# A change to a kernel

A Trainium2 kernel in raw Bass for eight cores. Each change is traced through the code before it is run; then its result is given, and at the end why.

## The inputs

From the reference program:

~~~python
kernel_name = 'mk_seq_postln_d4_jaxref_r8_7d17a3'
~~~

The reference program's inputs, by name, type and shape, before any split over the cores:

~~~text
L0_attn_x: float32 [16, 256, 128]
L0_attn_Wq: float32 [128, 128]
L0_attn_bq: float32 [128]
L0_attn_Wdown: float32 [128, 32]
L0_attn_bdown: float32 [32]
L0_attn_Wup: float32 [32, 256]
L0_attn_bup: float32 [256]
L0_attn_Wout: float32 [128, 128]
L0_attn_bout: float32 [128]
L0_ffn_wg1: float32 [128, 32]
L0_ffn_bg1: float32 [32]
L0_ffn_wg2: float32 [32, 8]
L0_ffn_w_in: float32 [8, 128, 256]
L0_ffn_w_out: float32 [8, 256, 128]
L1_attn_w_down_q: float32 [64, 128]
L1_attn_w_down_kv: float32 [64, 128]
L1_attn_w_up_q: float32 [1024, 64]
L1_attn_w_up_k: float32 [1024, 64]
L1_attn_w_up_v: float32 [1024, 64]
L1_attn_w_out: float32 [128, 1024]
L1_attn_ln_scale: float32 [128]
L1_attn_ln_bias: float32 [128]
L1_ffn_g_shared: float32 [128]
L1_ffn_W1_s: float32 [2, 128, 512]
L1_ffn_b1_s: float32 [2, 512]
L1_ffn_W2_s: float32 [2, 512, 128]
L1_ffn_b2_s: float32 [2, 128]
L1_ffn_g_routed: float32 [128]
L1_ffn_W1_r: float32 [8, 128, 512]
L1_ffn_b1_r: float32 [8, 512]
L1_ffn_W2_r: float32 [8, 512, 128]
L1_ffn_b2_r: float32 [8, 128]
L1_ffn_centroids: float32 [128, 8]
L2_attn_in_proj_w: float32 [512, 128]
L2_attn_conv_w: float32 [256, 4]
L2_attn_conv_b: float32 [256]
L2_attn_x_proj_w: float32 [40, 256]
L2_attn_dt_proj_w: float32 [256, 8]
L2_attn_dt_proj_b: float32 [256]
L2_attn_A_log: float32 [256, 16]
L2_attn_D: float32 [256]
L2_attn_out_proj_w: float32 [128, 256]
L2_ffn_shared_w1: float32 [512, 128]
L2_ffn_shared_w2: float32 [128, 512]
L2_ffn_experts_w1: float32 [8, 512, 128]
L2_ffn_experts_w2: float32 [8, 128, 512]
L2_ffn_gate_w: float32 [8, 128]
L3_attn_Wq: float32 [128, 128]
L3_attn_bq: float32 [128]
L3_attn_Wk: float32 [128, 128]
L3_attn_bk: float32 [128]
L3_attn_Wv: float32 [128, 128]
L3_attn_bv: float32 [128]
L3_attn_Wo: float32 [128, 128]
L3_attn_bo: float32 [128]
L3_ffn_w_gate: float32 [352, 128]
L3_ffn_w_up: float32 [352, 128]
L3_ffn_w_down: float32 [128, 352]
~~~

## The kernel

This version passes the check below. Parts that the changes do not touch are left out, as marked.

~~~python
from collections import namedtuple
from contextlib import ExitStack
import concourse.bass as bass
from concourse import mybir
F32, F32R, BF16 = mybir.dt.float32, mybir.dt.float32r, mybir.dt.bfloat16
ALU = mybir.AluOpType
ACT = mybir.ActivationFunctionType
AX = mybir.AxisListType
P = 128
NCORES = 8
SEQS, T, D = 16, 256, 128
S = SEQS // NCORES
NTOK = S * T
# ... lines 14 to 19 stand in the diff
class Room(ExitStack):
    def __init__(self, nc, tag, side):
        super().__init__()
        self.nc, self.tag, self.side = nc, tag, side
    def __call__(self, name, shape, dt=F32):
        return self.enter_context(self.nc.sbuf_tensor(f"{self.tag}_{name}", shape, dt, side=self.side))
class Chain:
    def __init__(self, eng, sem):
        self.eng, self.sem, self.k = eng, sem, 0
    def __call__(self, ins):
        self.k += 1
        ins.then_inc(self.sem, 1)
        self.eng.wait_ge(self.sem, self.k)
# ... lines 33 to 36 left out
class Tail:
    def __init__(self, prog, room, s, out_ps, turn_ps, gain=1):
        self.nc, self.prog, self.s, self.out_ps, self.turn_ps, self.gain = prog.nc, prog, s, out_ps, turn_ps, gain
        self.x = prog.X[:, s * KC:(s + 1) * KC, :]
        self.cols = slice(s * T, (s + 1) * T)
        def sem(name):
            return prog.semaphore(f"{room.tag}_{name}{s}")
        self.st, self.mv = room(f"stats{s}", [P, KC, 6]), room(f"meanvar{s}", [P, KC, 2])
        self.ve, self.rs = room(f"var{s}", [P, KC]), room(f"rstd{s}", [P, KC])
        self.y_ps, self.ve_done, self.rs_done, self.x_done = (sem("out_ready"), sem("var_ready"), sem("rstd_ready"),
                                                             sem("x_ready"))
        self.xt_ps, self.xh_kept = sem("xT_ready"), sem("xh_kept")
    def pe_residual(self):
        scaled = self.prog.idF if self.gain == 1 else self.prog.id2
# ... lines 51 to 68 left out
    def act(self, act):
        act.wait_ge(self.xt_ps, 1)
        act.activation(self.prog.XH[:, self.cols], self.turn_ps, ACT.Copy).then_inc(self.xh_kept, 1)
    def pe(self, pe):
        pe.wait_ge(self.x_done, 1)
# ... lines 74 to 79 stand in the diff
        self.group_sems = []
    def build(self):
        nc = self.nc
        with ExitStack() as c:
            self.X = c.enter_context(nc.sbuf_tensor("X", [P, NTILE, D], F32))
            self.XH = c.enter_context(nc.sbuf_tensor("XH", [P, NTOK], F32R))
            self.XL = c.enter_context(nc.sbuf_tensor("XL", [P, NTOK], F32R))
            self.idF = c.enter_context(nc.sbuf_tensor("idF", [P, P], F32))
# ... lines 88 to 93 stand in the diff
            def room(tag, side):
                return c.enter_context(Room(nc, tag, side))
            a0_room = room("a0", "right")
            a0_setup, a0 = self.head_attention(a0_room)
            a1_room, f0_room = room("a1", "left"), room("f0", "left")
            (a1_setup, a1_late_setup), a1 = self.latent_attention(a1_room)
            f0_setup, f0 = self.mixture(f0_room, "mlp", ACT.Gelu, 0, 2, turned=False)
            self.run(a0(self.load_x(a0_setup)), f0_setup, a1_setup, a1_late_setup)
# ... lines 102 to 106 left out
            self.run(a1(), f1_setup)
            a1_room.close()
            m2_room = room("m2", "left")
            m2_setups, m2 = self.selective_scan(m2_room)
            self.run(f1(), *m2_setups)
            f1_room.close()
            f2_room = room("f2", "right")
            f2_setup, f2 = self.mixture(f2_room, "logits", ACT.Silu, 1, 4, high_by="vector")
# ... lines 115 to 125 stand in the diff
    def run(self, main, *setups):
        nc = self.nc
        def ahead(engine):
            def programs(eng, parts=slice(None)):
                for setup in setups[parts]:
                    setup[Engines._fields.index(engine)](eng)
            return programs
        with nc.Block() as block:
            @block.sync
            def _(sp):
                main.sync(sp, ahead("sync"))
            @block.gpsimd
            def _(pool):
                main.gpsimd(pool, ahead("gpsimd"))
            @block.scalar
            def _(act):
                main.scalar(act, ahead("scalar"))
            @block.tensor
            def _(pe):
                main.tensor(pe, ahead("tensor"))
            @block.vector
            def _(dve):
                main.vector(dve, ahead("vector"))
        nc.clear_and_free_semaphores(self.group_sems)
        nc.all_engine_barrier()
        self.group_sems = []
    def keep_running(self, bank, n):
        for _ in range(n):
            self.nc.tensor.matmul(bank[:, 0:T], self.still[:, 0:P], self.still[:], start=True, stop=True)
# ... lines 155 to 157 left out
    def norm_stats(self, link, y, st, mv, ve, n, eps):
        v = self.nc.vector
        for t in range(n):
            ins = v.bn_stats(st[:, t, :], y[:, t, :])
# ... lines 162 to 164 left out
        for t in range(n):
            ins = v.bn_aggr(mv[:, t, :], st[:, t, :])
# ... lines 167 to 169 left out
    def load_x(self, first):
        nc, I = self.nc, self.ins
        xt_loaded, self.still_set = self.semaphore("xt_loaded"), self.semaphore("still_set")
# ... lines 173 to 182 left out
        def gpsimd(pool):
            pool.memset(self.still[:], 0.0).then_inc(self.still_set, 1)
            pool.memset(self.mhalf[:], -0.5)
            first.gpsimd(pool)
# ... lines 187 to 191 left out
        def vector(dve):
            first.vector(dve, 0)
            dve.wait_ge(self.x_high, 1)
            dve.tensor_tensor(self.XL[:], xt_in, self.XH[:].bitcast(F32), ALU.subtract).then_inc(self.x_low, 1)
            first.vector(dve, 1)
        return Engines(sync, gpsimd, scalar, first.tensor, vector)
    def head_attention(self, sb):
        nc, I, ps = self.nc, self.ins, self.ps
        H, DH, DL = 16, 8, 32
        SCALE = 1.0 / float(DH) ** 0.5
        def sem(name):
            return self.semaphore("a0_" + name)
        def both(make, name, *a):
            return [make(f"{name}{s}", *a) for s in range(S)]
        NW = 2 * D + DL
        NU = 3 * D
        w_in, up_in = sb("w_in", [P, NW]), sb("up_in", [DL, NU])
# ... lines 209 to 212 left out
        w_loaded, up_loaded, tables_loaded, loaded = (sem("weights_loaded"), sem("raising_loaded"), sem("tables_loaded"),
# ... lines 214 to 222 left out
        def setup_scalar(act, part):
            if part == 0:
                act.dma_start(w_in[:], I["a0_w"]).then_inc(w_loaded, 16)
            else:
                act.wait_ge(up_loaded, 16)
                act.activation(uh[:], up_in[:], ACT.Copy).then_inc(up_high, 1)
        def setup_vector(dve, part):
            if part == 0:
                dve.wait_ge(w_loaded, 16)
                dve.tensor_copy(wh[:], w_in[:]).then_inc(w_high, 1)
                dve.wait_ge(w_high, 1)
                dve.tensor_tensor(wl[:], w_in[:], wh[:].bitcast(F32), ALU.subtract).then_inc(w_low, 1)
            else:
                dve.wait_ge(up_high, 1)
                dve.tensor_tensor(ul[:], up_in[:], uh[:].bitcast(F32), ALU.subtract).then_inc(up_low, 1)
        setup = Engines(setup_sync, idle, setup_scalar, idle, setup_vector)
        def main(load):
            lat_h, lat_l = both(sb, "lat_h", [DL, T], F32R), both(sb, "lat_l", [DL, T], F32R)
            rope_t, qkv = both(sb, "rope_t", [P, 4, T]), both(sb, "qkv", [P, 3, T])
            ktok, qtok = sb("ktok", [P, NTILE, D]), sb("qtok", [P, H, DH])
# ... lines 243 to 249 stand in the diff
            vtok = [bD[n // KC][:, n % KC * P:(n % KC + 1) * P] for n in range(NTILE)]
            score = [bA[0][:, H * H:], bC[0][:, H * H:], bA[1][:, H * H:], bB[0][:, 0:H * H]]
            BY_POOL = NTILE - 1
            SUMMED_BY_PE, BLENT_BY_PE = (0, 1, 3), (0, 2)
            SHIFTED = (2, 0, 1, 3)
            q_ps, lat_ps, k_ps, v_ps = both(sem, "q_ready"), both(sem, "latent_ready"), both(sem, "k_ready"), both(sem, "v_projected")
            lat_split, lat_half = both(sem, "latent_split"), both(sem, "latent_high")
            products, qk_done = both(sem, "rope_products"), both(sem, "qk_ready")
            tok_ps, tok_kept, v_done = sem("token_major_ready"), sem("token_major_kept"), both(sem, "v_ready")
            vtok_ps = both(sem, "v_token_major_ready")
            by_pool, prod_done, s_ps = sem("pool_products_ready"), sem("qk_products_ready"), sem("scores_ready")
            shifted, exp_done, pv_done, o_ps = sem("scores_shifted"), sem("exp_done"), sem("pv_products_ready"), sem("blends_ready")
            on_done, ont_ps, ont_kept = both(sem, "normalised"), both(sem, "outT_ready"), both(sem, "outT_kept")
# ... lines 263 to 272 left out
            def gpsimd(pool, ahead):
                load.gpsimd(pool)
                for s in range(S):
                    for k in range(2):
                        pool.wait_ge(products[s], k + 1)
                        pool.tensor_tensor(qkv[s][:, k, :], rope_t[s][:, 2 * k, :], rope_t[s][:, 2 * k + 1, :],
                                           ALU.add).then_inc(qk_done[s], 1)
                n = BY_POOL
                pool.wait_ge(tok_kept, n + 1)
                pool.tensor_tensor(prod[:, n, :].rearrange("p (d h g) -> p d h g", d=DH, h=H),
                                   qtok[:].rearrange("p h d -> p d h").unsqueeze(3).broadcast_to([P, DH, H, H]),
                                   ktok[:, n, :].rearrange("p (d g) -> p d g", d=DH).unsqueeze(2).broadcast_to([P, DH, H, H]),
                                   ALU.mult).then_inc(by_pool, 1)
                ahead(pool)
                for s in range(S):
                    tail[s].pool(pool)
# ... lines 289 to 515 left out
    def mixture(self, sb, router, act_fn, n_shared, ht, rms=False, biases=False, turned=True,
                high_by="scalar"):
        nc, I, ps, tag = self.nc, self.ins, self.ps, sb.tag
        NR = 8
        NE = n_shared + NR
        H = ht * P
        NU = NE * ht
        NB = NTOK
        HP, HR = 4, 4
        small = H <= 2 * P
        RAW, WR = (4, 6) if small else (3, 3)
# ... lines 527 to 534 left out
        def sem(name):
            return self.semaphore(f"{tag}_{name}")
# ... lines 537 to 540 left out
        w_in = sb("w_in", [P, RAW, 2 * H])
# ... lines 542 to 642 left out
            def gpsimd(pool, ahead):
                def low(e):
                    pool.wait_ge(w_high, e - EARLY + 1)
                    pool.tensor_tensor(w_l[:, e % WR, :], w_in[:, e % RAW, :], w_h[:, e % WR, :].bitcast(F32),
                                       ALU.subtract).then_inc(w_low, 1)
                if rms:
                    pool.wait_ge(sse, 1)
                    pool.tensor_tensor(rs[:], ve[:], self.mhalf[:, 0:NTILE], ALU.pow).then_inc(rrs, 1)
                for e in range(NE):
                    if e + EARLY < NE:
                        low(e + EARLY)
                    r = e - n_shared
                    if acc_count(r) > 1 and 0 <= r < NR - 1:
                        pool.wait_ge(o_read, r + 1)
                        pool.wait_ge(acc_done, acc_count(r) - 1)
                        pool.tensor_tensor(acc[:], acc[:], tmp[:, r % 2, :], ALU.add).then_inc(acc_done, 1)
                    for k in range(e * ht, (e + 1) * ht):
                        ahead(pool, pieces(k))
                ahead(pool, slice(1))
                for s in range(S):
                    tail[s].pool(pool)
# ... lines 664 to 826 left out
                def wide(m):
                    return m[:].unsqueeze(2).broadcast_to([P, NTILE, NR])
# ... lines 829 to 948 left out
    def latent_attention(self, sb):
        nc, I, ps = self.nc, self.ins, self.ps
        H, DH = 16, 64
        SCALE = 1.0 / float(DH) ** 0.5
        NJ = H * DH // P
        HPC = P // DH
        HPB = 4
# ... lines 956 to 965 left out
        def sem(name):
            return self.semaphore("a1_" + name)
# ... lines 968 to 975 left out
        loaded, up_high, wd_high = sem("constants_loaded"), sem("up_high"), sem("down_high")
# ... lines 977 to 1001 left out
        def main():
# ... lines 1003 to 1005 left out
            RT, NP = 4, 6
            chunks = up_in[:].rearrange("p n (j t) -> p (n j) t", t=T)
            ot, qk = chunks[:, 0:NJ, :], chunks[:, NJ:NJ + RT, :]
# ... lines 1009 to 1039 left out
                return (g - 1, g) if 0 <= g < NG and g % 2 == 1 else ()
            def turned_at(c):
# ... lines 1042 to 1047 stand in the diff
            STATS0, NORM0, LOW0 = OUT0 + 1, OUT0 + 2, OUT0 + 3
# ... lines 1049 to 1055 stand in the diff
                for c in range(STEPS):
                    for r in range(2) if c < NG else ():
                        m = 2 * c + r
                        pool.wait_ge(rt_done, m + 1)
                        if m >= RT:
                            pool.wait_ge((qlow_done, klow_done)[r], (m - RT) // 2 + 1)
                            if r:
                                pool.wait_ge(hi_done, m - RT + 1)
                        pool.tensor_tensor(qk[:, m % RT, :], rt[:, m % RT, 0:T], rt[:, m % RT, T:2 * T], ALU.add).then_inc(add_done, 1)
                    if 1 <= c <= NG:
                        g = c - 1
# ... lines 1067 to 1072 stand in the diff
                        ahead(pool)
                tail[1].pool(pool)
            def scalar(act, ahead):
                for i in range(S):
                    act.wait_ge(hf_done, i + 1)
                    act.activation(hh[:, i * T:(i + 1) * T], hf[:, i * T:(i + 1) * T], ACT.Copy).then_inc(hh_done, 1)
                for i in range(S):
                    act.wait_ge(c_ps, i + 1)
                    act.activation(C[:, :, i * T:(i + 1) * T], ps[bLAT[i]][:].rearrange("p (r t) -> p r t", r=2),
                                   ACT.Copy).then_inc(ch_done, 1)
                def exp(n):
# ... lines 1084 to 1086 left out
                    act.activation(pt[:, n % NP, :], ps[bST[n % 2]][:], ACT.Exp, scale=SCALE).then_inc(exp_done, 1)
# ... lines 1088 to 1093 left out
                def turned(w):
# ... lines 1095 to 1101 left out
                for c in range(STEPS):
# ... lines 1103 to 1111 left out
                    if batch_at(c) is not None:
# ... lines 1113 to 1116 left out
                        act.activation(nm[:, b % 2, :], ps[bM][:, 0:T], ACT.Copy).then_inc(nm_kept, 1)
                    for i, k, half in values_at(c):
                        act.wait_ge(v_ps, values_before(i, k, half) + 1)
                        if i:
                            act.wait_ge(pv_done, (half + 1) * H // 2)
                        bank = bMISC if i else bPV[k]
                        act.activation(va[:, k, half * 8:(half + 1) * 8, 0:DH], ps[bank][:].rearrange("p (h d) -> p h d", d=DH),
# ... lines 1124 to 1129 stand in the diff
                ahead(act)
                turned(LAST_TURNS[1])
                tail[1].act(act)
            def tensor(pe, ahead):
                issued = {"values": 0, "turns": 0}
                self.keep_running(ps[bMISC], 44)
                pe.wait_ge(xn_done, 1)
                for t in range(NTILE):
# ... lines 1138 to 1147 left out
                def project(g, r):
# ... lines 1149 to 1153 left out
                    cols, col = slice(i * T, (i + 1) * T), slice(j * P, (j + 1) * P)
# ... lines 1155 to 1159 left out
                def values(i, k, half):
# ... lines 1161 to 1168 left out
                    bank = bMISC if i else bPV[k]
                    t, col = slice(i * T + k * P, i * T + (k + 1) * P), slice(half * 512, (half + 1) * 512)
# ... lines 1171 to 1294 left out
            def vector(dve, ahead):
# ... lines 1296 to 1323 left out
                def q_low(g):
                    dve.wait_ge(hi_done, 2 * g + 1)
                    v.tensor_tensor(QL[:, g % RQK, :], qk[:, 2 * g % RT, :], QH[:, g % RQK, :].bitcast(F32),
                                    ALU.subtract).then_inc(qlow_done, 1)
                def maximum(g, u):
                    n = 2 * g + u
                    dve.wait_ge(s_ps, n + 1)
                    col = u * DH + n % HPB
                    v.tensor_reduce(negm[:, n // HPB % 2, :, col:col + 1], ps[bM][:].rearrange("p (t k) -> p t k", t=KC),
                                    AX.X, ALU.max, negate=True).then_inc(max_done, 1)
                def normalise(g):
                    i, j = divmod(g, NJ)
# ... lines 1336 to 1339 left out
                    v.reciprocal(rec[:], heads[:, :, :, DH]).then_inc(rec_done, 1)
                    dve.wait_ge(rec_done, g + 1)
                    if i:
# ... lines 1343 to 1348 stand in the diff
                        for r in range(2):
                            product(c, r)
                    if 0 <= x < NG:
                        maximum(x, 0)
                    if 1 <= c <= NG:
                        q_low(c - 1)
# ... lines 1355 to 1360 stand in the diff
                    if c == STATS0:
                        tail[0].dve_stats(dve, link)
# ... lines 1363 to 1373 left out
    def selective_scan(self, sb):
        nc, I, ps = self.nc, self.ins, self.ps
        NST, KCONV, NCH = 16, 4, 2
        NB = NTOK
# ... lines 1378 to 1380 left out
        def sem(name):
            return self.semaphore("m2_" + name)
        w_in, wh, wl = sb("w_in", [P, 4 * P]), sb("wh", [P, 4 * P], F32R), sb("wl", [P, 4 * P], F32R)
        xp_w, dt_w, out_w = sb("xp_w", [P, NCH, P]), sb("dt_w", [P, NCH * P]), sb("out_w", [P, NCH, D])
        sel = sb("sel", [64, 2 * NST * P], F32R)
        cw, cvec, a_log, am = sb("cw", [P, NCH, KCONV]), sb("cvec", [P, NCH, 3]), sb("a_log", [P, NCH, NST]), sb("a", [P, NCH, NST])
        w_loaded, loaded, sel_loaded, w_high = (sem("weights_loaded"), sem("constants_loaded"), sem("selectors_loaded"),
# ... lines 1388 to 1405 left out
        def main():
            sz, xt, delta, dx, cv = (sb(n, [P, NCH, NB]) for n in ("sz", "xt", "delta", "dx", "cv"))
            bc, bc_hi, dbl = sb("bc", [64, NB], F32R), sb("bc_hi", [64, NB], F32R), sb("dbl", [P, NB])
            ab, en, rl, one, lw = (sb(n, [P, NCH, NB]) for n in ("abs", "en", "relu", "one", "log"))
# ... lines 1410 to 1428 left out
            def gpsimd(pool, ahead):
                ahead(pool)
                for q in range(NQ):
                    n = q // NCH
                    pool.wait_ge(h_done, q + 1)
                    pool.wait_ge(c_kept, n + 1)
                    if q >= RC:
                        pool.wait_ge(sum_done, q - RC + 1)
                    pool.tensor_tensor(hc[:, q % RC, :], h[:, q % RH, :], cs[:, n % 2, :], ALU.mult).then_inc(hc_done, 1)
                for s in range(S):
                    tail[s].pool(pool)
# ... lines 1440 to 1600 left out
    def window_attention(self, sb):
        nc, I, ps = self.nc, self.ins, self.ps
        W, H = 3, 16
        DH = D // H
        SCALE = 1.0 / 8.0 ** 0.5
        PAST = -1e30
        def sem(name):
            return self.semaphore("a3_" + name)
        def both(make, name, *a):
            return [make(f"{name}{s}", *a) for s in range(S)]
        w_in = sb("w_in", [P, 3 * D])
# ... lines 1612 to 1615 left out
        w_loaded, loaded, w_high = sem("weights_loaded"), sem("constants_loaded"), sem("weights_high")
        def setup_sync(sp):
            sp.dma_start(w_in[:], I["a3_w"]).then_inc(w_loaded, 16)
            rest = ((wo, "a3_wo"), (bo, "a3_bo"), (vec, "a3_vec"), (heads, "a3_heads"), (one_row, "one_row"))
# ... lines 1620 to 1632 left out
        def main():
            q = both(sb, "q", [P, T])
            prod, e, pv = both(sb, "prod", [P, W, T]), both(sb, "e", [P, W, T]), both(sb, "pv", [P, W, T])
            m, den, o, on = (both(sb, n, [P, T]) for n in ("m", "den", "o", "on"))
            rec, recw = both(sb, "rec", [P, KC, H]), both(sb, "recw", [P, KC, H, DH])
            bA, bB, bC, bD = [ps[0], ps[4]], [ps[1], ps[5]], [ps[2], ps[6]], [ps[3], ps[7]]
# ... lines 1639 to 1650 left out
            def gpsimd(pool, ahead):
                for s in range(S):
                    pool.wait_ge(qk_kept[s], 1)
                    pool.tensor_tensor(prod[s][:, 2, :], q[s][:], kp[s][:, 0:T], ALU.mult).then_inc(prod2_done[s], 1)
                for s in range(S):
                    pool.wait_ge(exp_done[s], 1)
                    pool.wait_ge(v_kept[s], 1)
                    pool.tensor_tensor(pv[s][:, 2, :], e[s][:, 2, :], vp[s][:, 0:T], ALU.mult)
                    pool.tensor_tensor(pv[s][:, 1, :], e[s][:, 1, :], vp[s][:, 1:T + 1], ALU.mult).then_inc(pv_done[s], 1)
                for s in range(S):
                    tail[s].pool(pool)
                ahead(pool)
            def scalar(act, ahead):
                for s in range(S):
                    act.wait_ge(qk_ps[s], 1)
                    act.activation(q[s][:], bA[s][:, 0:T], ACT.Identity, bias=vec[:, 0:1])
                    act.activation(kp[s][:, W - 1:], bA[s][:, T:2 * T], ACT.Identity, bias=vec[:, 1:2]).then_inc(qk_kept[s], 1)
# ... lines 1668 to 1679 stand in the diff
                    mm3(nc, bA[s][:, T:2 * T], wh[:, D:2 * D], wl[:, D:2 * D], xh, xl).then_inc(qk_ps[s], 1)
                for s in range(S):
                    xh, xl = self.XH[:, s * T:(s + 1) * T], self.XL[:, s * T:(s + 1) * T]
                    mm3(nc, bB[s][:, 0:T], wh[:, 2 * D:], wl[:, 2 * D:], xh, xl).then_inc(v_ps[s], 1)
                for s in range(S):
                    pe.wait_ge(prod_done[s], 1)
# ... lines 1686 to 1692 stand in the diff
                        mm = nc.tensor.matmul(bD[s][:, t * H:(t + 1) * H], den[s][:, t * P:(t + 1) * P], self.idF[:, 0:P:DH],
                                              start=True, stop=True)
                    mm.then_inc(dent_ps[s], 1)
                for s in range(S):
                    pe.wait_ge(rec_done[s], 1)
                    for t in range(KC):
                        mm = nc.tensor.matmul(bD[s][:, T + t * P:T + (t + 1) * P],
                                              recw[s][:, t, :, :].rearrange("p h d -> p (h d)"), self.idF[:],
# ... lines 1701 to 1711 left out
            def vector(dve, ahead):
# ... lines 1713 to 1735 left out
                for s in range(S):
                    dve.wait_ge(inverted[s], 1)
                    v.tensor_copy(recw[s][:], rec[s][:].unsqueeze(3).broadcast_to([P, KC, H, DH])).then_inc(rec_done[s], 1)
                for s in range(S):
                    dve.wait_ge(pv0_done[s], 1)
                    dve.wait_ge(pv_done[s], 1)
                    v.tensor_reduce(o[s][:], pv[s][:].rearrange("p j t -> p t j"), AX.X, ALU.add).then_inc(o_done[s], 1)
                for s in range(S):
                    dve.wait_ge(o_done[s], 1)
                    dve.wait_ge(rec_ps[s], 1)
                    v.tensor_tensor(on[s][:], o[s][:], bD[s][:, T:2 * T], ALU.mult).then_inc(on_done[s], 1)
# ... lines 1747 to 1750 left out
                ahead(dve)
            return Engines(sync, gpsimd, scalar, tensor, vector)
# ... lines 1753 to 1865 stand in the diff
                                                         both(sem, "silu_done"), both(sem, "h_done"))
            hqt_ps, hqt_kept = both(sem, "hqT_ready"), both(sem, "hqT_kept")
# ... lines 1868 to 1875 left out
            def gpsimd(pool, ahead):
                for s in range(S):
# ... lines 1878 to 1893 stand in the diff
                def silu(s, t):
                    act.wait_ge(gu_ps[s], t + 1)
                    act.activation(sl[s][:, t, :], bank[s][t][:, 0:NI], ACT.Silu).then_inc(silu_done[s], 1)
# ... lines 1897 to 1901 left out
                    silu(1, t)
# ... lines 1903 to 1919 stand in the diff
                        m = nc.tensor.transpose(bank[s][0][:, t * P:(t + 1) * P], xq[s][:, t, :], self.idF[:])
                    m.then_inc(xqt_ps[s], 1)
                def gate_up(s, t):
                    pe.wait_ge(xqt_kept[s], 1)
                    for half, w in ((0, wg), (2, wu)):
                        m = nc.tensor.matmul(bank[s][half + t][:, 0:NI], xqt[s][:, t * P:(t + 1) * P], w[:, 0:NI],
# ... lines 1926 to 1932 stand in the diff
                for t in range(KC):
                    gate_up(1, t)
                pe.wait_ge(zeros, S)
                for s in range(S):
                    pe.wait_ge(h_done[s], 1)
                    self.keep_running(bank[s][3], (55, 16)[s])
                    pe.wait_ge(q_done[s], 2)
# ... lines 1940 to 1951 left out
            def vector(dve, ahead):
                v = nc.vector
                link = Chain(dve, chain)
                def scaled(s, n):
                    def done(ins):
                        ins.then_inc(scale_done[s], 1)
# ... lines 1958 to 1972 stand in the diff
                        m = v.tensor_tensor(h[s][:, t * NI:(t + 1) * NI], bank[s][2 + t][:, 0:NI], sl[s][:, t, :], ALU.mult)
                    m.then_inc(h_done[s], 1)
                for s in range(S):
# ... lines 1976 to 1988 stand in the diff
    f = np.arange(n_t, dtype=np.float32)[:, None] * inv[None, :]
    return np.cos(f).astype(np.float32), np.sin(f).astype(np.float32)
def layout_weights(inp):
# ... lines 1992 to 1998 left out
    H, DH, DL = 16, 8, 32
    swap = np.arange(D).reshape(H, 2, DH // 2)[:, ::-1, :].reshape(-1)
    wq, wd = f["L0_attn_Wq"], f["L0_attn_Wdown"]
# ... lines 2002 to 2015 left out
    sign = np.where(np.arange(D) % DH < DH // 2, -1, 1).astype(np.float32)
# ... lines 2017 to 2073 left out
    wd = cat([f["L3_ffn_w_down"], np.zeros((D, 384 - 352), np.float32)], 1)
# ... lines 2075 to 2088 left out
    ins = {k[3:]: nc.dram_tensor(k, v.shape, mybir.dt.from_np(v.dtype), kind="ExternalInput").ap()
           for k, v in arrays[0].items()}
# ... lines 2091 to 2094 left out
~~~

## The check

Each version is built for the chip and then run in the instruction-level simulator with its race detector on. The run must end, and the outputs must be finite and agree with the reference within bounds. A version can fail by a data race, a semaphore race, a deadlock, NaN or inf, wrong values, a read of memory that it has not written, or a refusal by the build. The simulator fills memory that was never written with NaN and refuses most reads of bytes that still belong to an earlier tile.

## Change 1, to the kernel above

~~~diff
--- before.py
+++ after.py
@@ -14,6 +14,8 @@
 KC = T // P
 NTILE = NTOK // P
 LN_EPS = 1e-5
+NI = 352
+WIDE = (NI + P - 1) // P * P
 Engines = namedtuple("Engines", "sync gpsimd scalar tensor vector")
 def idle(eng):
     pass
@@ -74,6 +76,48 @@
         for t in range(KC):
             m = self.nc.tensor.transpose(self.turn_ps[:, t * P:(t + 1) * P], self.x[:, t, :], self.prog.idF[:])
         m.then_inc(self.xt_ps, 1)
+class Fp4:
+    BL = 16
+    MAGIC = 1.5 * 2.0 ** 22
+    SPLIT = 2.0 ** 22 + 1.0
+    BELOW = 1.0 - 2.0 ** -24
+    def __init__(self, nc, room, tag, n):
+        self.nc = nc
+        self.ab, self.v, self.u, self.w, self.r, self.sg, self.ss = (
+            room(f"{name}{tag}", [P, n]) for name in ("abs", "scaled", "upper", "rest", "code", "sign", "signscale"))
+        self.am, self.sc, self.rsc = (room(f"{name}{tag}", [P, n // self.BL]) for name in ("absmax", "scale", "rscale"))
+    def wide(self, t, N):
+        return t[:, 0:N // self.BL].unsqueeze(2).broadcast_to([P, N // self.BL, self.BL])
+    def blocks(self, t):
+        return t.rearrange("p (b k) -> p b k", k=self.BL)
+    def act_sign(self, act, src, N, done):
+        act.activation(self.ab[:, 0:N], src, ACT.Abs).then_inc(done, 1)
+        act.activation(self.sg[:, 0:N], src, ACT.Sign).then_inc(done, 1)
+    def pool_signed_scale(self, pool, N, done):
+        pool.tensor_tensor(self.blocks(self.ss[:, 0:N]), self.blocks(self.sg[:, 0:N]), self.wide(self.sc, N),
+                           ALU.mult).then_inc(done, 1)
+    def dve_scale(self, link, src, N, scale_done):
+        v, B = self.nc.vector, N // self.BL
+        link(v.tensor_reduce(self.am[:, 0:B], self.blocks(src), AX.X, ALU.max, apply_absolute_value=True))
+        link(v.tensor_scalar(self.sc[:, 0:B], self.am[:, 0:B], 1.0 / 6.0, 1e-12, ALU.mult, ALU.max))
+        scale_done(v.reciprocal(self.rsc[:, 0:B], self.sc[:, 0:B]))
+    def dve_scaled(self, link, N):
+        v = self.nc.vector
+        v_, u_ = self.v[:, 0:N], self.u[:, 0:N]
+        link(v.tensor_tensor(self.blocks(v_), self.blocks(self.ab[:, 0:N]), self.wide(self.rsc, N), ALU.mult))
+        link(v.tensor_scalar(u_, v_, self.BELOW, 1.0, ALU.mult, ALU.max))
+    def dve_parts(self, link, N):
+        v = self.nc.vector
+        v.tensor_scalar(self.r[:, 0:N], self.v[:, 0:N], self.BELOW, self.MAGIC, ALU.mult, ALU.add)
+        link(v.scalar_tensor_tensor(self.w[:, 0:N], self.u[:, 0:N], self.SPLIT, self.u[:, 0:N], ALU.mult, ALU.subtract))
+    def dve_sum(self, link, N):
+        v = self.nc.vector
+        u_, w_, r_ = self.u[:, 0:N], self.w[:, 0:N], self.r[:, 0:N]
+        link(v.scalar_tensor_tensor(w_, u_, self.SPLIT, w_, ALU.mult, ALU.subtract))
+        link(v.scalar_tensor_tensor(r_, r_, self.MAGIC + 1.0, w_, ALU.min, ALU.add))
+    def dve_rounded(self, out, N, view=lambda t: t):
+        return self.nc.vector.scalar_tensor_tensor(out, view(self.r[:, 0:N]), self.MAGIC + 1.0, view(self.ss[:, 0:N]),
+                                                   ALU.subtract, ALU.mult)
 class Program:
     def __init__(self, nc, ins, out):
         self.nc, self.ins, self.out = nc, ins, out
@@ -88,6 +132,7 @@
             self.id2 = c.enter_context(nc.sbuf_tensor("id2", [P, P], F32))
             self.mhalf = c.enter_context(nc.sbuf_tensor("mhalf", [P, 8], F32))
             self.still = c.enter_context(nc.sbuf_tensor("still", [P, T], BF16))
+            self.wq = c.enter_context(nc.sbuf_tensor("wq", [P, 3 * WIDE], F32))
             self.pad = c.enter_context(nc.sbuf_tensor("pad", [P, 1], F32))
             self.ps = [c.enter_context(nc.psum_tensor(f"bank{i}", [P, 512], F32)) for i in range(8)]
             self.out_done = [nc.alloc_semaphore(name=f"out_done{s}") for s in range(S)]
@@ -115,11 +160,11 @@
             self.run(m2(), f2_setup)
             m2_room.close()
             f3_room, a3_room = room("f3", "left"), room("a3", "left")
-            f3_setups, f3 = self.fp4_mlp(f3_room)
+            f3_turns, f3 = self.fp4_mlp(f3_room)
             a3_setup, a3 = self.window_attention(a3_room)
-            self.run(f2(), a3_setup, *f3_setups)
+            self.run(f2(), a3_setup)
             f2_room.close()
-            self.run(a3())
+            self.run(a3(), f3_turns())
             a3_room.close()
             self.run(f3())
             f3_room.close()
@@ -243,7 +288,8 @@
             prod = sb("prod", [P, NTILE, H * H * DH])
             s_, mx, pe_ = sb("s", [P, NTILE, H, H]), sb("mx", [P, NTILE, H]), sb("p", [P, NTILE, H, H])
             den, rec = sb("den", [P, NTILE, H]), sb("rec", [P, NTILE, H])
-            on, ot = sb("on", [P, NTILE, H, DH]), both(sb, "ot", [P, T])
+            on = rope_t[1][:, 0:2, :].rearrange("p k (n h d) -> p (k n) h d", h=H, d=DH)
+            ot = both(sb, "ot", [P, T])
             bA, bB, bC, bD = ([ps[4 * s + n] for s in range(S)] for n in range(4))
             tail = [Tail(self, sb, s, bD[s][:, 0:T], bD[s][:, T:2 * T]) for s in range(S)]
             tok = [(bA, bC)[n % KC][n // KC] for n in range(NTILE)]
@@ -1042,6 +1088,14 @@
                 g = c - SCORE_LAG - 5
                 return g // 2 if 0 <= g < NG - 2 and g % 2 == 0 else None
             LAST_TURNS = (NG // 2 - 2, NG // 2 - 1)
+            fw, fw_in = Fp4(nc, sb, "w", WIDE), sb("fw_in", [P, 3 * WIDE])
+            fw_loaded, fw_sign, fw_scale, fw_scaled, fw_signscale, fw_rounded, fw_chain = (
+                sem("mlp_loaded"), sem("mlp_sign"), sem("mlp_scale"), sem("mlp_scaled"), sem("mlp_signscale"), sem("mlp_rounded"),
+                sem("mlp_chain"))
+            PIECES = 5
+            SIGN_AT, SIGNSCALE_AT = (2, 7, 11), (5, 9, 15)
+            def third(k):
+                return slice(k * WIDE, (k + 1) * WIDE)
             def projected_early(c):
                 return c < NG and c > 0 and len(weighed_at(c - 1)) > 0
             OUT0 = NJ + SCORE_LAG + 4
@@ -1049,7 +1103,9 @@
             def values_before(i, k, half):
                 return i * 2 * KC + half * KC + k
             def sync(sp, ahead):
+                sp.dma_start(fw_in[:], I["f3_w"]).then_inc(fw_loaded, 16)
                 ahead(sp)
+                sp.wait_ge(fw_loaded, 16)
             def gpsimd(pool, ahead):
                 pool.wait_ge(ve_done, 1)
                 pool.tensor_tensor(rs[:], ve[:], self.mhalf[:, 0:NTILE], ALU.pow).then_inc(rs_done, 1)
@@ -1067,6 +1123,13 @@
                         pool.wait_ge(hi_done, 2 * g + 2)
                         pool.tensor_tensor(KL[:, g % RQK, :], qk[:, (2 * g + 1) % RT, :], KH[:, g % RQK, :].bitcast(F32),
                                            ALU.subtract).then_inc(klow_done, 1)
+                    if c in SIGNSCALE_AT:
+                        k = SIGNSCALE_AT.index(c)
+                        pool.wait_ge(fw_sign, 2 * k + 2)
+                        pool.wait_ge(fw_scale, k + 1)
+                        if k:
+                            pool.wait_ge(fw_rounded, k)
+                        fw.pool_signed_scale(pool, WIDE, fw_signscale)
                     if c == STATS0:
                         tail[0].pool(pool)
                     if c == NG:
@@ -1124,6 +1187,13 @@
                                        ACT.Copy).then_inc(v_kept, 1)
                     if turned_at(c) is not None:
                         turned(turned_at(c))
+                    if c in SIGN_AT:
+                        k = SIGN_AT.index(c)
+                        act.wait_ge(fw_loaded, 16)
+                        if k:
+                            act.wait_ge(fw_scaled, k)
+                            act.wait_ge(fw_signscale, k)
+                        fw.act_sign(act, fw_in[:, third(k)], WIDE, fw_sign)
                     if c == LOW0:
                         tail[0].act(act)
                 turned(LAST_TURNS[0])
@@ -1343,6 +1413,28 @@
                         dve.wait_ge(ot_ps, j // 2 + 1)
                     v.tensor_tensor(o[:, :, HPC * j:HPC * (j + 1), :], heads[:, :, :, 0:DH],
                                     rec[:].unsqueeze(3).broadcast_to([P, KC, HPC, DH]), ALU.mult).then_inc(on_done, 1)
+                fw_link = Chain(dve, fw_chain)
+                def quantise(n):
+                    k, part = divmod(n, PIECES)
+                    def scaled(ins):
+                        ins.then_inc(fw_scale, 1)
+                        dve.wait_ge(fw_scale, k + 1)
+                    if part == 0:
+                        dve.wait_ge(fw_loaded, 16)
+                        if k:
+                            dve.wait_ge(fw_signscale, k)
+                        fw.dve_scale(fw_link, fw_in[:, third(k)], WIDE, scaled)
+                    if part == 1:
+                        dve.wait_ge(fw_sign, 2 * k + 1)
+                        fw.dve_scaled(fw_link, WIDE)
+                        dve.sem_inc(fw_scaled, 1)
+                    if part == 2:
+                        fw.dve_parts(fw_link, WIDE)
+                    if part == 3:
+                        fw.dve_sum(fw_link, WIDE)
+                    if part == 4:
+                        dve.wait_ge(fw_signscale, k + 1)
+                        fw.dve_rounded(self.wq[:, third(k)], WIDE).then_inc(fw_rounded, 1)
                 for c in range(STEPS):
                     x = c - MAX_LAG
                     if c < NG and not projected_early(c):
@@ -1355,6 +1447,8 @@
                     if 0 <= x < NG:
                         maximum(x, 1)
                     for n, y in enumerate(weighed_at(c)):
+                        if y < 3 * PIECES:
+                            quantise(y)
                         normalise(y)
                         if projected_early(c + 1):
                             product(c + 1, n)
@@ -1668,12 +1762,11 @@
                 for s in range(S):
                     act.wait_ge(v_ps[s], 1)
                     act.activation(vp[s][:, W - 1:], bB[s][:, 0:T], ACT.Identity, bias=vec[:, 2:3]).then_inc(v_kept[s], 1)
+                ahead(act)
                 for s in range(S):
                     act.wait_ge(shifted[s], 1)
                     act.activation(e[s][:], e[s][:], ACT.Exp, scale=SCALE).then_inc(exp_done[s], 1)
-                ahead(act)
             def tensor(pe, ahead):
-                ahead(pe)
                 for s in range(S):
                     xh, xl = self.XH[:, s * T:(s + 1) * T], self.XL[:, s * T:(s + 1) * T]
                     mm3(nc, bA[s][:, 0:T], wh[:, 0:D], wl[:, 0:D], xh, xl)
@@ -1686,7 +1779,8 @@
                     nc.tensor.matmul(bC[s][:], heads[:], prod[s][:, 0:2, :].rearrange("p j t -> p (j t)"), start=True, stop=True)
                     pe.wait_ge(prod2_done[s], 1)
                     nc.tensor.matmul(bA[s][:, 0:T], heads[:], prod[s][:, 2, :], start=True, stop=True).then_inc(s_ps[s], 1)
-                self.keep_running(bD[0], 26)
+                ahead(pe)
+                self.keep_running(bD[0], 14)
                 for s in range(S):
                     pe.wait_ge(den_done[s], 1)
                     for t in range(KC):
@@ -1753,113 +1847,39 @@
         return setup, main
     def fp4_mlp(self, sb):
         nc, I, ps = self.nc, self.ins, self.ps
-        BL = 16
-        NI = 352
-        NCH = (NI + P - 1) // P
-        NIP = NCH * P
+        NCH = WIDE // P
+        NIP = WIDE
         NH = KC * NI
         NX = KC * D
-        NWQ = 3 * NIP // S
-        assert NWQ <= NH and NI % BL == 0
-        MAGIC = 1.5 * 2.0 ** 22
-        SPLIT = 2.0 ** 22 + 1.0
-        BELOW = 1.0 - 2.0 ** -24
         def sem(name):
             return self.semaphore("f3_" + name)
         def both(make, name, *a):
             return [make(f"{name}{s}", *a) for s in range(S)]
-        def wide(t, N):
-            return t[:, 0:N // BL].unsqueeze(2).broadcast_to([P, N // BL, BL])
-        def split16(t):
-            return t.rearrange("p (b k) -> p b k", k=BL)
-        ab, v_, u_, w_, r_, sg, ss_ = (both(sb, n, [P, NH]) for n in ("abs", "scaled", "upper", "rest", "code", "sign",
-                                                                      "signscale"))
-        am, sc, rsc = (both(sb, n, [P, NH // BL]) for n in ("absmax", "scale", "rscale"))
-        w_in, wq = sb("w_in", [P, 3 * NIP]), sb("wq", [P, 3 * NIP])
-        loaded, w_chain = sem("weights_loaded"), sem("weights_chain")
-        w_sign, w_scale, w_signscale = both(sem, "weights_sign"), both(sem, "weights_scale"), both(sem, "weights_signscale")
-        def sign(act, s, src, N, done):
-            act.activation(ab[s][:, 0:N], src, ACT.Abs).then_inc(done[s], 1)
-            act.activation(sg[s][:, 0:N], src, ACT.Sign).then_inc(done[s], 1)
-        def signed_scale(pool, s, N, signs, scales, done):
-            pool.wait_ge(*signs)
-            pool.wait_ge(*scales)
-            pool.tensor_tensor(split16(ss_[s][:, 0:N]), split16(sg[s][:, 0:N]), wide(sc[s], N), ALU.mult).then_inc(done[s], 1)
-        def code_scale(link, s, src, N, scale_done):
-            v = nc.vector
-            link(v.tensor_reduce(am[s][:, 0:N // BL], split16(src), AX.X, ALU.max, apply_absolute_value=True))
-            link(v.tensor_scalar(sc[s][:, 0:N // BL], am[s][:, 0:N // BL], 1.0 / 6.0, 1e-12, ALU.mult, ALU.max))
-            scale_done(v.reciprocal(rsc[s][:, 0:N // BL], sc[s][:, 0:N // BL]))
-        def code_scaled(link, s, N):
-            v = nc.vector
-            v_s, u_s = v_[s][:, 0:N], u_[s][:, 0:N]
-            link(v.tensor_tensor(split16(v_s), split16(ab[s][:, 0:N]), wide(rsc[s], N), ALU.mult))
-            link(v.tensor_scalar(u_s, v_s, BELOW, 1.0, ALU.mult, ALU.max))
-        def code_parts(link, s, N):
-            v = nc.vector
-            v.tensor_scalar(r_[s][:, 0:N], v_[s][:, 0:N], BELOW, MAGIC, ALU.mult, ALU.add)
-            link(v.scalar_tensor_tensor(w_[s][:, 0:N], u_[s][:, 0:N], SPLIT, u_[s][:, 0:N], ALU.mult, ALU.subtract))
-        def code_sum(link, s, N):
-            v = nc.vector
-            u_s, w_s, r_s = u_[s][:, 0:N], w_[s][:, 0:N], r_[s][:, 0:N]
-            link(v.scalar_tensor_tensor(w_s, u_s, SPLIT, w_s, ALU.mult, ALU.subtract))
-            return v.scalar_tensor_tensor(r_s, r_s, MAGIC + 1.0, w_s, ALU.min, ALU.add)
-        def rounded(s, out, N, view=lambda t: t):
-            return nc.vector.scalar_tensor_tensor(out, view(r_[s][:, 0:N]), MAGIC + 1.0, view(ss_[s][:, 0:N]),
-                                                  ALU.subtract, ALU.mult)
-        w_link = Chain(nc.vector, w_chain)
-        def half(s):
-            return slice(s * NWQ, (s + 1) * NWQ)
-        def load_weights(sp):
-            sp.dma_start(w_in[:], I["f3_w"]).then_inc(loaded, 16)
-        def weights_sign(s):
+        wg, wu, wd = sb("wg", [P, NIP]), sb("wu", [P, NIP]), sb("wd", [P, NCH, D])
+        def turn_weights():
+            turned, kept = sem("weightsT_ready"), sem("weightsT_kept")
+            banks = ps[3], ps[7], ps[3]
             def scalar(act):
-                act.wait_ge(loaded, 16)
-                sign(act, s, w_in[:, half(s)], NWQ, w_sign)
-            return scalar
-        def weights_signed_scale(s):
-            def gpsimd(pool):
-                signed_scale(pool, s, NWQ, (w_sign[s], 2), (w_scale[s], 1), w_signscale)
-            return gpsimd
-        def weights_scale(s):
-            def vector(dve):
-                def scale_done(ins):
-                    ins.then_inc(w_scale[s], 1)
-                    dve.wait_ge(w_scale[s], 1)
-                dve.wait_ge(loaded, 16)
-                code_scale(w_link, s, w_in[:, half(s)], NWQ, scale_done)
-            return vector
-        def weights_scaled(s):
-            def vector(dve):
-                dve.wait_ge(w_sign[s], 1)
-                code_scaled(w_link, s, NWQ)
-            return vector
-        def weights_parts(s):
-            def vector(dve):
-                code_parts(w_link, s, NWQ)
-            return vector
-        def weights_sum(s):
-            def vector(dve):
-                w_link(code_sum(w_link, s, NWQ))
-            return vector
-        def weights_rounded(s):
-            def vector(dve):
-                dve.wait_ge(w_signscale[s], 1)
-                rounded(s, wq[:, half(s)], NWQ)
-            return vector
-        setups = []
-        for s in range(S):
-            setups += [Engines(idle if s else load_weights, weights_signed_scale(s), weights_sign(s), idle, weights_scale(s))]
-            setups += [Engines(idle, idle, idle, idle, piece(s))
-                       for piece in (weights_scaled, weights_parts, weights_sum, weights_rounded)]
+                for k, (dst, bank) in enumerate(zip((wg[:], wu[:], wd[:].rearrange("p c d -> p (c d)")), banks)):
+                    act.wait_ge(turned, k + 1)
+                    act.activation(dst, bank[:, 0:NIP], ACT.Copy).then_inc(kept, 1)
+            def tensor(pe):
+                for k, bank in enumerate(banks):
+                    if bank in banks[:k]:
+                        pe.wait_ge(kept, banks.index(bank) + 1)
+                    for j in range(NCH):
+                        m = nc.tensor.transpose(bank[:, j * P:(j + 1) * P],
+                                                self.wq[:, (k * NCH + j) * P:(k * NCH + j + 1) * P], self.idF[:])
+                    m.then_inc(turned, 1)
+            return Engines(idle, idle, scalar, tensor, idle)
         def main():
-            wg, wu, wd = sb("wg", [P, NIP]), sb("wu", [P, NIP]), sb("wd", [P, NCH, D])
+            fp4 = [Fp4(nc, sb, s, NH) for s in range(S)]
             xq, xqt = both(sb, "xq", [P, KC, D]), both(sb, "xqt", [P, T])
             sl, h, hq = both(sb, "silu", [P, KC, NI]), both(sb, "h", [P, NH]), both(sb, "hq", [P, KC, NIP])
             hqt = both(sb, "hqt", [P, NCH, T])
             bank = [ps[0:4], ps[4:8]]
             tail = [Tail(self, sb, s, bank[s][2][:, 0:T], None) for s in range(S)]
-            w_t, w_kept, zeros = sem("weightsT_ready"), sem("weightsT_kept"), sem("zeros")
+            zeros = sem("zeros")
             sign_done, scale_done, ss_done, q_done = (both(sem, "sign_done"), both(sem, "scale_done"), both(sem, "signscale_done"),
                                                       both(sem, "quantised"))
             xqt_ps, xqt_kept, gu_ps, silu_done, h_done = (both(sem, "xqT_ready"), both(sem, "xqT_kept"), both(sem, "gate_up_ready"),
@@ -1878,16 +1898,14 @@
                     pool.memset(hq[s][:, :, NI:], 0.0).then_inc(zeros, 1)
                 for n, N in ((1, NX), (2, NH)):
                     for s in range(S):
-                        signed_scale(pool, s, N, (sign_done[s], 2 * n), (scale_done[s], n), ss_done)
+                        pool.wait_ge(sign_done[s], 2 * n)
+                        pool.wait_ge(scale_done[s], n)
+                        fp4[s].pool_signed_scale(pool, N, ss_done[s])
                 for s in range(S):
                     tail[s].pool(pool)
             def scalar(act, ahead):
                 for s in range(S):
-                    sign(act, s, self.X[:, s * KC:(s + 1) * KC, :].rearrange("p c d -> p (c d)"), NX, sign_done)
-                act.wait_ge(w_t, 1)
-                act.activation(wg[:], ps[1][:, 0:NIP], ACT.Copy)
-                act.activation(wu[:], ps[2][:, 0:NIP], ACT.Copy)
-                act.activation(wd[:], ps[3][:, 0:NIP].rearrange("p (c d) -> p c d", c=NCH), ACT.Copy).then_inc(w_kept, 1)
+                    fp4[s].act_sign(act, self.X[:, s * KC:(s + 1) * KC, :].rearrange("p c d -> p (c d)"), NX, sign_done[s])
                 def input_turned(s):
                     act.wait_ge(xqt_ps[s], 1)
                     act.activation(xqt[s][:], bank[s][0][:, 0:T], ACT.Copy).then_inc(xqt_kept[s], 1)
@@ -1903,17 +1921,12 @@
                 for s in range(S):
                     act.wait_ge(ss_done[s], 1)
                     act.wait_ge(h_done[s], 1)
-                    sign(act, s, h[s][:], NH, sign_done)
+                    fp4[s].act_sign(act, h[s][:], NH, sign_done[s])
                 for s in range(S):
                     act.wait_ge(hqt_ps[s], 1)
                     act.activation(hqt[s][:, 0:2, :], bank[s][0][:].rearrange("p (c t) -> p c t", c=2), ACT.Copy)
                     act.activation(hqt[s][:, 2, :], bank[s][1][:, 0:T], ACT.Copy).then_inc(hqt_kept[s], 1)
             def tensor(pe, ahead):
-                for k in range(3):
-                    for j in range(NCH):
-                        col = slice((k * NCH + j) * P, (k * NCH + j + 1) * P)
-                        m = nc.tensor.transpose(ps[k + 1][:, j * P:(j + 1) * P], wq[:, col], self.idF[:])
-                m.then_inc(w_t, 1)
                 def turn_input(s):
                     pe.wait_ge(q_done[s], 1)
                     for t in range(KC):
@@ -1926,7 +1939,6 @@
                                              start=True, stop=True)
                     m.then_inc(gu_ps[s], 1)
                 turn_input(0)
-                pe.wait_ge(w_kept, 1)
                 gate_up(0, 0)
                 turn_input(1)
                 gate_up(0, 1)
@@ -1958,15 +1970,15 @@
                         dve.wait_ge(scale_done[s], n)
                     return done
                 def code(s, src, N, n):
-                    code_scale(link, s, src, N, scaled(s, n))
+                    fp4[s].dve_scale(link, src, N, scaled(s, n))
                     dve.wait_ge(sign_done[s], 2 * n - 1)
-                    code_scaled(link, s, N)
-                    code_parts(link, s, N)
-                    link(code_sum(link, s, N))
+                    fp4[s].dve_scaled(link, N)
+                    fp4[s].dve_parts(link, N)
+                    fp4[s].dve_sum(link, N)
                 for s in range(S):
                     code(s, self.X[:, s * KC:(s + 1) * KC, :].rearrange("p c d -> p (c d)"), NX, 1)
                     dve.wait_ge(ss_done[s], 1)
-                    rounded(s, xq[s][:].rearrange("p c d -> p (c d)"), NX).then_inc(q_done[s], 1)
+                    fp4[s].dve_rounded(xq[s][:].rearrange("p c d -> p (c d)"), NX).then_inc(q_done[s], 1)
                 for s in range(S):
                     for t in range(KC):
                         dve.wait_ge(silu_done[s], t + 1)
@@ -1976,13 +1988,13 @@
                     dve.wait_ge(h_done[s], 1)
                     code(s, h[s][:], NH, 2)
                     dve.wait_ge(ss_done[s], 2)
-                    rounded(s, hq[s][:, :, 0:NI], NH, lambda t: t.rearrange("p (c n) -> p c n", c=KC)).then_inc(q_done[s], 1)
+                    fp4[s].dve_rounded(hq[s][:, :, 0:NI], NH, lambda t: t.rearrange("p (c n) -> p c n", c=KC)).then_inc(q_done[s], 1)
                 for s in range(S):
                     tail[s].dve_stats(dve, link)
                 for s in range(S):
                     tail[s].dve_norm(dve)
             return Engines(sync, gpsimd, scalar, tensor, vector)
-        return setups, main
+        return turn_weights, main
 def _rope_table(n_t, dim):
     import numpy as np
     inv = (1.0 / (10000.0 ** (np.arange(0, dim, 2, dtype=np.float32) / np.float32(dim)))).astype(np.float32)
~~~

### Trace

Step 1. The hunks in order.
- `NI`, `WIDE` = (352+127)//128*128 = 384.
- New class `Fp4`: seven `[P, n]` and three `[P, n//16]` scratch buffers, plus ACT, Pool and DVE pieces.
- `self.wq` `[P, 1152]`, program-wide.
- Run order: f2 runs without f3 setups; a3 runs with `f3_turns()`.
- a0: `on` becomes a view of `rope_t[1]`.
- a1: `fw`, `fw_in`, seven semaphores, a DMA on sync, `pool_signed_scale` at c = 5, 9, 15, `act_sign` at c = 2, 7, 11, and `quantise(0..14)` on DVE.
- a3: `ahead(act)` moves before the exps; `ahead(pe)` moves after the score matmuls; `keep_running(bD[0], 14)` replaces 26.
- fp4_mlp: `turn_weights` on banks `ps[3], ps[7], ps[3]`; main uses `fp4[s]`; the `w_t` and `w_kept` waits go.

Step 2. a0's `on`. `rope_t[1][:, 0:2, :]` is `[P, 2, 256]`, and `(n h d)` = 2*16*8 gives four tiles of 128. Its old readers are the Pool adds, `rope_t[s][:, 2*k, :]` with s = 1, k = 0, which increment `qk_done[1]`. Normalisation follows tokens, products, scores and exps, and sequence 1's tokens are derived from those sums. The writing lines are not printed, but the chain of waits behind sequence 1's tokens likely orders the reuse.

Step 3. a1's buffers across thirds. Does ACT overwrite `ab` or `sg` too soon? For k = 1 it waits `fw_scaled` 1, incremented after `dve_scaled`, whose second `link` has waited; `ab` is read by then. It also waits `fw_signscale` 1, so Pool has read `sg`. `sc` is rewritten in part 0 only after `dve.wait_ge(fw_signscale, k)`. `ss` is rewritten after `pool.wait_ge(fw_rounded, k)`. These close.

Step 4. Does DVE read its own results unsafely? `dve_parts` issues the `r` write without a link, then links `w`. VectorE is a strict FIFO queue, so the wait on the later instruction covers `r`. `dve_sum` now links both of its instructions, so `dve_rounded` reads a finished `r`. The removed outer `link(code_sum(...))` has moved inside. `wq` gets thirds 0, 1 and 2 from `quantise(4)`, `(9)` and `(14)`. With NG = 16, y runs to 15, so all 15 pieces are issued.

Step 5. Can the a1 waits form a cycle? Pool at c = 5 needs `fw_sign` 2 (ACT at c = 2) and `fw_scale` 1 (`quantise(0)`). ACT at c = 7 needs `fw_scaled` 1 (`quantise(1)`) and `fw_signscale` 1. Pool at c = 9 needs `fw_sign` 4, `fw_scale` 2 (`quantise(5)`) and `fw_rounded` 1 (`quantise(4)`). Pool at c = 15 needs `fw_sign` 6, `fw_scale` 3 (`quantise(10)`) and `fw_rounded` 2 (`quantise(9)`).
The pairs (0,1), (4,5) and (10,11) fall at steps 1+L, 5+L and 11+L. If L is 4 these are 5, 9 and 15, exactly the Pool's steps, and Pool has already issued its adds for each. The first line of `weighed_at` and the value of `SCORE_LAG` are left out, so L is not known. No cycle shows in the printed lines.

Step 6. Space. `Fp4(384)` takes 7*1536 + 3*96 = 11040 bytes per partition, `fw_in` 4608 and `wq` 4608. The other rooms are partly left out, so no total can be formed.

Step 7. a3 with the turns: is there a deadlock? PE issues the score matmuls, then the turns. ACT reaches `ahead(act)` after `v_kept` and waits `turned` 1. The score matmuls need `prod_done` and `prod2_done`, fed by `qk_kept`, which ACT gave earlier. ACT then reaches the exps. No cycle.

Step 8. The turn banks, by hand.
- k = 0: bank `ps[3]`, three transposes into columns 0:384, `turned` = 1.
- k = 1: `ps[7]`, `turned` = 2.
- k = 2: `ps[3]` again; `banks.index(bank) + 1` = 1, so `pe.wait_ge(kept, 1)` lets ACT finish the first read. Three transposes follow, `turned` = 3.

ACT reads `bank[:, 0:NIP]` for `wd` after `act.wait_ge(turned, 3)` and increments `kept` to 3. Who waits for `kept` 3, or even 2? Inside `turn_weights`, nobody.

Step 9. What does PE issue after the third turn? The diff prints `ahead(pe)` and then directly `self.keep_running(bD[0], 14)`. `bD` is `[ps[3], ps[7]]`, so `bD[0]` is `ps[3]`. `keep_running` issues `matmul(bank[:, 0:T], self.still[:, 0:P], self.still[:], ...)`, fourteen matmuls writing columns 0:256 of `ps[3]` on all partitions, with no wait at all. ACT's third read covers columns 0:384 of the same bank and can start only once `turned` reaches 3, just as PE moves on to those writes.

Step 10. Does a later wait close it? `pe.wait_ge(den_done[s], 1)` depends on the exps, which ACT issues after its third copy, but it stands behind `keep_running`. It orders the den matmuls into `ps[3]` and `ps[7]`, not the fourteen. The Trainium skill's PSUM page says that TensorE writing and ScalarE reading one bank and quadrant together is a collision, and that the hardware does not arbitrate. `still` is zero, so columns 0:256 of `wd` could also be lost. The old code filled the same bank safely, because its weight turns ran in f3 behind a Block boundary.

Step 11. The rest of f3. `wg`, `wu` and `wd` are written in a3's Block and read in the next, across `all_engine_barrier`, so dropping `w_kept` is sound. The f3 scratch is created in `main()` after a3's room closes.

Step 12. Weighing. The a1 pipeline holds as far as it is printed. The unordered pair in a3 is on adjacent printed lines and present on every schedule: PE's keep-alive matmuls into `ps[3]` against ACT's copy of the third turned weight. The forecast is a data race on that bank, with a smaller chance of an earlier build or wait fault in unseen lines.

Verdict before the run: it fails with a data race (chance of passing: 4 in 100).

### Result

The version failed with a data race.

~~~text
PsumBankConflict: PSUM bank conflict (core 0): Activation READ(bank3) and the earlier PE WRITE(bank3) both use PSUM bank 3, partitions 0-31, and nothing orders them: the earlier instruction is PE instruction #1841 and engine Activation is only synchronized with PE instructions through #1827.
Prior Instruction I-5799 :  PE Matmult out=[dt.float32@bank3_set:[[512, 128], [1, 256]]] in=[dt.bfloat16@still_set:[[256, 128], [1, 256]], dt.bfloat16@still_set:[[256, 128], [1, 128]]] start_tensor_calc=True stop_tensor_calc=True tile_size=(128, 128) tile_position=(0, 0) 
Current Instruction I-5743 : ACT Activation wait:S[f3_weightsT_ready]>=3 out=[dt.float32@f3_wd_set:[[384, 128], [1, 384]]] in=[dt.float32@bank3_set:[[512, 128], [1, 384]], 0, 1, 0] func=ActivationFunctionType.Copy  update:S[f3_weightsT_kept]++1
~~~

## Trying a fix

Step 9 found it: PE #1841 is the last of fourteen `keep_running` matmuls after the third turn's last transpose, #1827, and Activation I-5743 reads bank3 into `f3_wd` behind `f3_weightsT_ready` 3 only. PE must wait for `kept` 3 before leaving the turns.

~~~diff
--- before.py
+++ after.py
@@ -1872,4 +1872,5 @@
                                                 self.wq[:, (k * NCH + j) * P:(k * NCH + j + 1) * P], self.idF[:])
                     m.then_inc(turned, 1)
+                pe.wait_ge(kept, len(banks))
             return Engines(idle, idle, scalar, tensor, idle)
         def main():
~~~

The wait puts every later PE write to `ps[3]` and `ps[7]` behind all three ACT copies. ACT needs only `turned` 3, already issued by PE, before the third copy, so no cycle forms. `kept` reaches exactly 3, incremented by ACT alone. No space is added. The remaining risk is a fault in f3, or in left-out a3 lines, that the conflict hid; it looks small. Chance of passing: 92 in 100.

The patched version passed the check.

The pass confirms that the added wait orders the reported pair; the patched version was not run on a chip. It cures the fault and keeps the whole change, giving up only the overlap of the fillers with the last copies.

## Why change 1 failed

The rule, from the message and the Trainium skill's PSUM page, is that two engines need an order per bank and quadrant. Before the change the weight turns ran in f3, so a Block boundary kept a3's fillers away from them. The result on a chip could be wrong where the two accesses overlap in time: the page says colliding reads mostly return wrong data. Here zeros could also overwrite `wd`'s source.

The trace in hindsight. The forecast was right. Steps 8, 9 and 10 decided it, and they hold. Step 10 gives only part of the reason why the old code was safe: inside f3 the removed `pe.wait_ge(w_kept, 1)` also held the gate and up matmuls back from banks that ACT was still reading.

Step 4's `NG` = 16 and step 5's lag rest on left-out lines; step 5 says so for the lag, step 4 does not for `NG`. Step 7's `prod_done` and step 10's path from the exps to `den_done` also run through left-out lines. The patched version's pass settles the open doubts about space in step 6 and the a1 and a3 waits in steps 5 and 7, for the simulator.

To carry over. When PSUM work is moved into the middle of another phase, take each bank it leaves to be read by another engine and find the host phase's next access to the same bank and quadrant by any other engine, filler matmuls included. That access must be ordered after the read, by a wait in front of it, through a chain of waits or by a barrier such as the Block boundary; a wait later on the queue does not order it.
